# A change to a kernel

A Trainium2 kernel in Tile. Each change is traced through the code before it is run; then its result is given, and at the end why.

## The inputs

From the reference program:

~~~python
kernel_name = 'mk_gnn_resnorm_d2_gnn_r8_e5a633'
~~~

The reference program's inputs, by name, type and shape:

~~~text
x: float32 [6250, 256]
src: int32 [100000]
dst: int32 [100000]
L0_gnn_weight: float32 [512, 256]
L0_gnn_bias: float32 [256]
L1_gnn_W_gc: float32 [256, 256]
L1_gnn_b_gc: float32 [256]
L1_gnn_W_res: float32 [256, 256]
L1_gnn_b_res: float32 [256]
L1_gnn_Wg: float32 [256, 64]
L1_gnn_bg: float32 [64]
L1_gnn_w1: float32 [64, 256, 512]
L1_gnn_b1: float32 [64, 512]
L1_gnn_w2: float32 [64, 512, 256]
L1_gnn_b2: float32 [64, 256]
L1_gnn_gamma: float32 [256]
L1_gnn_beta: float32 [256]
~~~

## The kernel

This version passes the check below. Parts that the changes do not touch are left out, as marked.

~~~python
from contextlib import ExitStack
import concourse.bass as bass
import concourse.tile as tile
from concourse import mybir
from concourse.bass import ds
from concourse.masks import make_identity
from concourse._compat import with_exitstack
F32 = mybir.dt.float32
F16 = mybir.dt.float16
BF16 = mybir.dt.bfloat16
I32 = mybir.dt.int32
AF = mybir.ActivationFunctionType
OP = mybir.AluOpType
AX = mybir.AxisListType
PSUM = bass.MemoryType.PSUM
DRAM = bass.MemoryType.DRAM
P = 128
N = 6250
D = 256
E = 100000
H = 512
NEXP = 64
CAP = 1024
EPS = 1e-5
NT = (N + P - 1) // P
NCH = (E + P - 1) // P
ETAIL = E - (NCH - 1) * P
NPAD = NT * P
DENSE = 8 * P
DCH = 308
DWIN = 10
DMAXG = 8
AWIN = 512
# ... lines 34 to 41 stand in the diff
OUTSIDE = float(1 << 20)
def rows(t):
    return min(P, N - t * P)
def edge_groups(c0, c1, width, most):
    groups = []
    while c0 < c1:
        g = 1
        while g < min(most, c1 - c0):
            e0, e1 = c0 * P, (c0 + g + 1) * P
            per = E * E / (2.0 * N * e1)
            if N * (e1 / E) ** 2 - N * (e0 / E) ** 2 + 1 + 5 * (e1 - e0) ** 0.5 / per > width:
                break
            g += 1
        groups.append((c0, g))
# ... lines 56 to 60 left out
def gnn_moe_kernel(
    ctx: ExitStack,
# ... lines 63 to 78 left out
    L1_gnn_b2,
# ... lines 80 to 82 left out
):
    nc = tc.nc
    def inclusive_sums(pool, start, n, tag):
        cur, step = start, 1
        while step < n:
            nxt = pool.tile([P, n], F32, name=f"{tag}_{step}")
            nc.vector.tensor_copy(nxt[:, :step], cur[:, :step])
            nc.vector.tensor_add(nxt[:, step:], cur[:, step:], cur[:, : n - step])
            cur, step = nxt, 2 * step
        return cur
    def ceil_div_p(pool, res, v, shape, tag):
        i = pool.tile(shape, I32, name=f"{tag}_i")
        nc.vector.tensor_scalar(i, v, float(P - 1), None, op0=OP.add)
        nc.vector.tensor_single_scalar(i, i, 7, op=OP.arith_shift_right)
        nc.vector.tensor_copy(res, i)
    dram = ctx.enter_context(tc.tile_pool(name="dram", bufs=1, space=DRAM))
    const = ctx.enter_context(tc.tile_pool(name="const", bufs=1))
# ... lines 100 to 107 stand in the diff
    nc.gpsimd.iota(iota_p, pattern=[[0, 1]], base=0, channel_multiplier=1,
                   allow_small_or_imprecise_dtypes=True)
    iota_row = const.tile([P, P], F32, name="iota_row")
    nc.gpsimd.iota(iota_row, pattern=[[1, P]], base=0, channel_multiplier=0,
                   allow_small_or_imprecise_dtypes=True)
    eps_col = const.tile([P, 1], F32, name="eps_col")
    nc.vector.memset(eps_col, EPS)
    ones = const.tile([P, P], F32, name="ones")
    nc.vector.memset(ones, 1.0)
    def bcast_row(v, n, tag):
        t = const.tile([P, n], F32, name=tag)
        nc.sync.dma_start(t, bass.AP(tensor=v.tensor, offset=v.offset, ap=[[0, P], [1, n]]))
# ... lines 120 to 126 stand in the diff
    rsq_in = gp.tile([P, NT], F32, name="rsq_in")
    with ExitStack() as gctx:
        ep = gctx.enter_context(tc.tile_pool(name="ep", bufs=1))
        src_i = ep.tile([P, NCH], I32, name="src_i")
        nc.sync.dma_start(src_i, src_t)
        iota_win = ep.tile([P, AWIN], F32, name="iota_win")
        nc.gpsimd.iota(iota_win, pattern=[[1, AWIN]], base=0, channel_multiplier=0,
                       allow_small_or_imprecise_dtypes=True)
        iota_h = ep.tile([P, DWIN * NT], F16, name="iota_h")
        nc.vector.tensor_copy(iota_h, iota_win[:, : DWIN * NT])
        iota_bf = ep.tile([P, P], BF16, name="iota_bf")
        nc.vector.tensor_copy(iota_bf, iota_row)
        ones_bf = ep.tile([P, 1], BF16, name="ones_bf")
# ... lines 140 to 145 left out
        base_i = ep.tile([1, ng], I32, name="base_i")
        wlo = ep.tile([P, ng], F32, name="wlo")
        whi = ep.tile([P, ng], F32, name="whi")
        extra = ep.tile([1, 1], I32, name="extra")
        with tc.tile_pool(name="pl", bufs=1) as pl, tc.tile_pool(name="pps", bufs=1, space=PSUM) as pps:
            dst_i = pl.tile([P, NCH], I32, name="dst_i")
# ... lines 152 to 155 left out
            nc.vector.tensor_scalar(top, ones, iota_p, None, op0=OP.is_gt)
# ... lines 157 to 163 left out
            base = pl.tile([P, NCH], F32, name="base")
            groups = DGRP + GGRP
            i = 0
            while i < len(groups):
# ... lines 168 to 173 left out
                nc.vector.tensor_copy(base[:, run].rearrange("p (n g) -> p n g", g=g),
                                      gv[:, :, 0:1].to_broadcast([P, n, g]))
                i += n
            nc.vector.tensor_scalar_min(base[:, :DCH], base[:, :DCH], float(DENSE - DWIN))
            gbase = pl.tile([P, ng], F32, name="gbase")
            i = 0
            while i < ng:
# ... lines 181 to 184 left out
                nc.vector.tensor_copy(gbase[:, i : i + n],
                                      base[:, c0 : c0 + n * g].rearrange("p (n g) -> p g n", g=g)[:, 0, :])
                i += n
            nc.vector.tensor_copy(base_i, gbase[0:1, :])
            wdst = pl.tile([P, ng], I32, name="wdst")
            nc.vector.tensor_scalar(wdst, gbase, iota_p, None, op0=OP.add)
            wtmp = pl.tile([P, ng], I32, name="wtmp")
            nc.vector.tensor_single_scalar(wtmp, wdst, 7, op=OP.arith_shift_right)
            nc.vector.tensor_copy(whi, wtmp)
            nc.vector.tensor_single_scalar(wtmp, wdst, P - 1, op=OP.bitwise_and)
            nc.vector.tensor_copy(wlo, wtmp)
            nc.vector.tensor_sub(rel, dst_f, base)
            out_w = pl.tile([P, NCH], F32, name="out_w")
            nc.vector.tensor_scalar(out_w[:, :DCH], rel[:, :DCH], float(DWIN), None, op0=OP.is_ge)
            nc.vector.tensor_scalar(out_w[:, DCH:], rel[:, DCH:], float(P), None, op0=OP.is_ge)
            nc.vector.scalar_tensor_tensor(out_w, rel, 0.0, out_w, op0=OP.is_lt, op1=OP.add)
            real = pl.tile([P, 1], F32, name="real")
            nc.vector.tensor_scalar(real, iota_p, float(ETAIL), None, op0=OP.is_lt)
            nc.vector.tensor_mul(out_w[:, NCH - 1 :], out_w[:, NCH - 1 :], real)
            bad = pl.tile([P, 1], F32, name="bad")
            nc.vector.tensor_reduce(bad, out_w, AX.X, OP.max)
# ... lines 206 to 209 left out
            nc.vector.tensor_scalar(extra, any_bad[0:1, :], float(NCH), None, op0=OP.mult)
            nc.vector.tensor_scalar(any_bad, any_bad, OUTSIDE, None, op0=OP.mult)
            hi_i = pl.tile([P, NCH], I32, name="hi_i")
            nc.vector.tensor_single_scalar(hi_i, src_i, 7, op=OP.arith_shift_right)
            nc.vector.tensor_copy(hi, hi_i)
            lo_i = pl.tile([P, NCH], I32, name="lo_i")
            nc.vector.tensor_single_scalar(lo_i, src_i, P - 1, op=OP.bitwise_and)
            nc.vector.tensor_copy(lo, lo_i)
            nc.vector.scalar_tensor_tensor(rel[:, :DCH], hi[:, :DCH], float(DWIN), rel[:, :DCH],
                                           op0=OP.mult, op1=OP.add)
            nc.vector.tensor_scalar(rel, rel, any_bad, None, op0=OP.add)
            nc.vector.tensor_scalar(real, real, -OUTSIDE, OUTSIDE, op0=OP.mult, op1=OP.add)
            nc.vector.tensor_add(hi[:, NCH - 1 :], hi[:, NCH - 1 :], real)
            nc.vector.tensor_scalar(nrel, rel[:, DCH:], -1.0, None, op0=OP.mult)
        adj_pool = gctx.enter_context(tc.tile_pool(name="adj_pool", bufs=1))
        adj = adj_pool.tile([P, NT, DENSE], BF16, name="adj")
        nc.gpsimd.memset(adj.rearrange("p t d -> p (t d)").bitcast(F32), 0.0)
        nc.vector.memset(acc, 0.0)
# ... lines 228 to 238 stand in the diff
                st = c.enter_context(tc.tile_pool(name="st", bufs=1))
                ohp = c.enter_context(tc.tile_pool(name="ohp", bufs=4))
                ohg = c.enter_context(tc.tile_pool(name="ohg", bufs=8))
                wk = c.enter_context(tc.tile_pool(name="wkg", bufs=2))
                ps1 = c.enter_context(tc.tile_pool(name="ps1", bufs=1, space=PSUM))
                ps2 = c.enter_context(tc.tile_pool(name="ps2", bufs=2, space=PSUM))
                nbuf = 8
                bufs = [st.tile([P, width], F32, name=f"rows{i}") for i in range(nbuf)]
                if build:
                    for b in bufs:
                        nc.vector.memset(b[:, D:], 1.0)
                    pdeg = ps1.tile([P, NT], F32, name="pdeg")
                def later(queue, wait, fn):
                    queue.append([wait, fn])
                def tick(queue):
                    for item in queue:
                        item[0] -= 1
                    while queue and queue[0][0] <= 0:
                        queue.pop(0)[1]()
                def window_rows(ch):
                    oh = ohg.tile([P, P], F32, name="oh")
                    if build:
                        nc.scalar.activation(oh, iota_row, AF.Abs, bias=nrel[:, ch - DCH : ch - DCH + 1])
                        nc.scalar.activation(oh, oh, AF.Relu, bias=ones[:, 0:1], scale=-1.0)
                    else:
                        nc.vector.tensor_scalar(oh, iota_row, rel[:, ch : ch + 1], None, op0=OP.is_equal)
                    return oh
                def gathered():
                    ahead = 4
                    ready = [window_rows(DCH + i) for i in range(ahead)]
                    queue = []
                    for j, (c0, g) in enumerate(GGRP, start=len(DGRP)):
                        po = ps2.tile([P, width], F32, name="po")
                        for ch in range(c0, c0 + g):
                            r = bufs[ch % nbuf]
                            nc.gpsimd.indirect_dma_start(
                                out=r[:, :D], out_offset=None, in_=table,
                                in_offset=bass.IndirectOffsetOnAxis(ap=src_i[:, ch : ch + 1], axis=0))
                            if ch + ahead < NCH:
                                ready.append(window_rows(ch + ahead))
                            nc.tensor.matmul(po, ready.pop(0), r, start=(ch == c0), stop=(ch == c0 + g - 1))
                            if ch == c0 + g - 1:
                                finish(queue, po, j)
# ... lines 282 to 286 left out
                def finish(queue, po, j):
                    sums = wk.tile([P, width], F32, name="sums")
                    nc.scalar.copy(sums, po)
                    pt = ps1.tile([P, 2, P], F32, name="pt")
                    def turn():
                        for h in range(2):
                            nc.tensor.transpose(pt[:, h, :], sums[:, h * P : (h + 1) * P], ident)
                        if build:
                            ohw = ohp.tile([P, P], F32, name="ohw")
                            nc.vector.tensor_scalar(ohw, iota_row, wlo[:, j : j + 1], None, op0=OP.is_equal)
                            ohn = ohp.tile([P, NT], F32, name="ohn")
                            nc.vector.tensor_scalar(ohn, iota_row[:, :NT], whi[:, j : j + 1], sums[:, D:],
                                                    op0=OP.is_equal, op1=OP.mult)
                            later(queue, 2, lambda: nc.tensor.matmul(pdeg, ohw, ohn, start=(j == len(DGRP)),
                                                                     stop=(j == ng - 1)))
                    def add():
                        b = nc.vector.value_load(base_i[0:1, j : j + 1], min_val=0, max_val=N - 1)
                        a = acc[:, :, ds(b, P)]
                        nc.vector.tensor_add(a, a, pt)
                    later(queue, 3, turn)
                    later(queue, 5, add)
                def counts():
                    with tc.tile_pool(name="psa", bufs=3, space=PSUM) as psa,                             tc.tile_pool(name="psh", bufs=1, space=PSUM) as psh:
# ... lines 310 to 312 left out
                        for j, (c0, g) in enumerate(DGRP):
# ... lines 314 to 327 left out
                        def add(j, pa):
# ... lines 329 to 331 left out
                        ahead = 2
                        ready = [part(o[0], o[1] is not None) for o in order[:ahead]]
                        for i, (ch, j, first, last) in enumerate(order):
                            if i + ahead < NCH:
                                ready.append(part(order[i + ahead][0], order[i + ahead][1] is not None))
                            ohl, ohh, oha = ready.pop(0)
                            nc.tensor.matmul(ph, ohl, ohh, start=(i == 0), stop=(i == NCH - 1))
                            if j is not None:
# ... lines 340 to 342 left out
                                if last:
                                    later(queue, 3, lambda j=j, pa=pa: add(j, pa))
# ... lines 345 to 349 left out
                def dense():
                    nw = DENSE // AWIN
                    with tc.tile_pool(name="psd", bufs=1, space=PSUM) as psd:
                        pd = [[psd.tile([P, AWIN], F32, name=f"pd{h}{w}") for w in range(nw)] for h in range(2)]
                        def split(t):
# ... lines 355 to 358 left out
                            nc.scalar.copy(x3[:, 0, :], xt)
                            nc.vector.tensor_sub(rest, xt, x3[:, 0, :])
                            nc.scalar.copy(x3[:, 1, :], rest)
# ... lines 362 to 378 left out
                    if build:
                        nt = DENSE // P
                        row = st.tile([1, DENSE], F32, name="row")
                        with tc.tile_pool(name="psg", bufs=1, space=PSUM) as psg:
                            pg = [psg.tile([1, AWIN], F32, name=f"pg{w}") for w in range(nw)]
                            for t in range(NT):
                                for w in range(nw):
                                    nc.tensor.matmul(pg[w], ones_bf, adj[:, t, w * AWIN : (w + 1) * AWIN],
# ... lines 387 to 389 left out
                            for w in range(nw):
                                nc.vector.tensor_copy(row[:, w * AWIN : (w + 1) * AWIN], pg[w])
                            pc = psg.tile([P, nt], F32, name="pc")
                            for t in range(nt):
                                nc.tensor.matmul(pc[:, t : t + 1], row[:, t * P : (t + 1) * P], ones[0:1, 0:1],
                                                 start=True, stop=True)
                            nc.vector.memset(deg[:, nt:], 0.0)
                            nc.vector.tensor_copy(deg[:, :nt], pc)
                            yield 1.0
                def beside():
                    if build:
                        yield from counts()
                    yield from dense()
                load = 49 * 3 + 2.4 + ((DCH + (NCH - DCH) * 0.4 + 23) if build else 0)
                done = 0.0
                side = beside()
                pace = load / (NCH - DCH - 6)
                with tc.manual_schedule(engines={mybir.EngineType.PE, mybir.EngineType.DVE,
                                                 mybir.EngineType.Activation}):
# ... lines 409 to 415 stand in the diff
                        pass
                    if build:
                        nc.vector.tensor_add(deg, deg, pdeg)
            n_extra = nc.values_load(extra[0:1, 0:1], min_val=0, max_val=NCH)
            with ExitStack() as c:
                wk = c.enter_context(tc.tile_pool(name="wkx", bufs=2))
                ps = c.enter_context(tc.tile_pool(name="psx", bufs=2, space=PSUM))
                with tc.For_i(0, n_extra, 1) as ch:
                    si = wk.tile([P, 1], I32, name="si")
                    nc.vector.tensor_copy(si, src_i[:, ds(ch, 1)])
                    di = wk.tile([P, 1], I32, name="di")
                    nc.sync.dma_start(di, dst_t[:, ds(ch, 1)])
                    to = wk.tile([P, 1], F32, name="to")
                    nc.vector.tensor_copy(to, di)
                    r = wk.tile([P, D], F32, name="r")
                    nc.gpsimd.indirect_dma_start(out=r, out_offset=None, in_=table,
                                                 in_offset=bass.IndirectOffsetOnAxis(ap=si[:, 0:1], axis=0))
                    for w0_ in range(0, NPAD, AWIN):
                        w = min(AWIN, NPAD - w0_)
                        tw = wk.tile([P, 1], F32, name="tw")
                        nc.vector.tensor_scalar(tw, to, float(-w0_), None, op0=OP.add)
                        oh = wk.tile([P, AWIN], F32, name="ohx")
                        nc.vector.tensor_scalar(oh[:, :w], iota_win[:, :w], tw, None, op0=OP.is_equal)
                        px = ps.tile([P, 2, AWIN], F32, name="px")
# ... lines 440 to 443 left out
                        if build:
                            pc = ps.tile([P, AWIN // P], F32, name="pc")
# ... lines 446 to 452 left out
        with ExitStack() as c:
            w1p = c.enter_context(tc.tile_pool(name="w1p", bufs=1))
            wk = c.enter_context(tc.tile_pool(name="wk", bufs=2))
            ps = c.enter_context(tc.tile_pool(name="psc", bufs=2, space=PSUM))
# ... lines 457 to 459 left out
            for t, v in ((bias0_b, L0_gnn_bias), (bxx_b, L1_gnn_b_gc), (bxx2, L1_gnn_b_res)):
                nc.scalar.dma_start(t, bass.AP(tensor=v.tensor, offset=v.offset, ap=[[0, P], [1, D]]))
# ... lines 462 to 476 left out
            for t in range(NT):
                row = slice(t * P, (t + 1) * P)
                xt = wk.tile([P, D], F32, name="xt")
                nc.scalar.dma_start(xt, x[row, :])
                tt = wk.tile([P, 2, P], F32, name="tt")
                nc.sync.dma_start(tt, xtv[:, :, row])
                xb = wk.tile([P, D], F32, name="xb")
                nc.gpsimd.tensor_add(xb, xt, bias0_b)
                po = ps.tile([P, 2, D], F32, name="po")
                for k in range(2):
                    nc.tensor.matmul(po[:, 0, :], tt[:, k, :], w0[:, k, :], start=(k == 0), stop=(k == 1))
                for k in range(2):
                    nc.tensor.matmul(po[:, 1, :], acc[:, k, row], w0[:, 2 + k, :], start=(k == 0), stop=(k == 1))
                nc.gpsimd.memset(acc[:, :, row], 0.0)
                ag = wk.tile([P, D], F32, name="ag")
                nc.scalar.activation(ag, po[:, 1, :], AF.Copy, scale=rdeg[:, t : t + 1])
                o = wk.tile([P, D], F32, name="o")
                nc.vector.tensor_add(o, ag, po[:, 0, :])
# ... lines 495 to 501 left out
                nc.vector.scalar_tensor_tensor(z, o, rn, xb, op0=OP.mult, op1=OP.add)
# ... lines 503 to 507 left out
                nc.scalar.activation(sd, mv[:, 1:2], AF.Sqrt, bias=eps_col)
                nc.vector.reciprocal(sd, sd)
                x1 = wk.tile([P, D], F32, name="x1")
                nc.vector.tensor_scalar(x1, z, mv[:, 0:1], sd, op0=OP.subtract, op1=OP.mult)
                nc.scalar.dma_start(x1_rows[row, :], x1)
                hh = wk.tile([P, D], F32, name="hh")
                nc.scalar.activation(hh, x1, AF.Copy, scale=rsq_out[:, t : t + 1])
                nc.sync.dma_start(h_rows[row, :], hh)
                pt2 = ps.tile([P, 2, P], F32, name="pt2")
                for k in range(2):
                    nc.tensor.transpose(pt2[:, k, :], x1[:, k * P : (k + 1) * P], ident)
                t2 = wk.tile([P, 2, P], F32, name="t2")
                nc.scalar.copy(t2, pt2)
                pr = ps.tile([P, D], F32, name="pr")
# ... lines 522 to 525 left out
                nc.sync.dma_start(xx_rows[row, :], xr)
            nc.gpsimd.memset(acc[:, :, NPAD:], 0.0)
        edge_pass(h_rows, False)
        assert not fills
    xx_pool = ctx.enter_context(tc.tile_pool(name="xx_pool", bufs=1))
    xx_all = xx_pool.tile([P, NT, D], F32, name="xx_all")
    with ExitStack() as c:
        wk = c.enter_context(tc.tile_pool(name="wke", bufs=4))
        ps = c.enter_context(tc.tile_pool(name="pse", bufs=3, space=PSUM))
        wgc = wk.tile([P, 2, D], F32, name="wgc")
        nc.scalar.dma_start(wgc, L1_gnn_W_gc.rearrange("(k p) n -> p k n", p=P))
        for t in range(NT):
            row = slice(t * P, (t + 1) * P)
            xr = wk.tile([P, D], F32, name="xr")
            nc.scalar.dma_start(xr, xx_rows[row, :])
            pg = ps.tile([P, D], F32, name="pg")
# ... lines 542 to 565 stand in the diff
        nc.sync.dma_start(bg_b, bass.AP(tensor=L1_gnn_bg.tensor, offset=L1_gnn_bg.offset, ap=[[0, P], [1, NEXP]]))
        b1s = rp.tile([NEXP, H], F32, name="b1s")
        nc.sync.dma_start(b1s, L1_gnn_b1)
        lg = rp.tile([P, NT, NEXP], F32, name="lg")
        nc.vector.memset(lg[:, NT - 1, :], 0.0)
        for t in range(NT):
            n = rows(t)
            pt = ps.tile([P, 2, P], F32, name="pt")
            for k in range(2):
                nc.tensor.transpose(pt[:, k, :n], xx_all[:n, t, k * P : (k + 1) * P], ident[:n, :n])
            xt = wk.tile([P, 2, P], F32, name="xt")
            nc.scalar.copy(xt[:, :, :n], pt[:, :, :n])
            pl = ps.tile([P, NEXP], F32, name="pl")
            for k in range(2):
                nc.tensor.matmul(pl[:n], xt[:, k, :n], wg[:, k, :], start=(k == 0), stop=(k == 1))
            nc.vector.tensor_add(lg[:n, t, :], pl[:n], bg_b[:n])
        sh = [P, NT, NEXP]
        enum = rp.tile([P, NEXP], F32, name="enum")
        nc.vector.tensor_scalar(enum, iota_row[:, :NEXP], float(-NEXP), None, op0=OP.add)
        live = rp.tile([P, 1], F32, name="live")
# ... lines 586 to 598 stand in the diff
        for sel in (sel1, sel2):
            nc.vector.tensor_scalar(sel[:, NT - 1, :], sel[:, NT - 1, :], live, None, op0=OP.mult)
        both = rp.tile(sh, BF16, name="both")
        nc.vector.tensor_add(both, sel1, sel2)
        ex = rp.tile([P, NT], F32, name="ex")
        nc.vector.tensor_sub(ex, top[:, 1, :], top[:, 0, :])
        nc.scalar.activation(ex, ex, AF.Exp)
        nc.vector.tensor_scalar(gate1, ex, 1.0, None, op0=OP.add)
        nc.vector.reciprocal(gate1, gate1)
        nc.vector.tensor_mul(gate2, gate1, ex)
        upper = rp.tile([P, P], BF16, name="upper")
        nc.vector.tensor_scalar(upper, iota_row, iota_p, None, op0=OP.is_gt)
        ones_bf = rp.tile([P, P], BF16, name="ones_bf")
        nc.vector.memset(ones_bf, 1.0)
        rank = rp.tile(sh, F32, name="rank")
        base = rp.tile([P, NT + 1, NEXP], F32, name="base")
        nc.vector.memset(base[:, 0, :], 0.0)
        for t0 in range(0, NT, RB):
            blk = slice(t0, t0 + RB)
            pb = ps.tile([P, RB, NEXP], F32, name="pb")
            nc.tensor.matmul(pb, upper, both[:, blk, :], start=True, stop=True)
            ptot = ps.tile([P, RB, NEXP], F32, name="ptot")
            nc.tensor.matmul(ptot, ones_bf, both[:, blk, :], start=True, stop=True)
            for t in range(RB):
                nc.vector.tensor_add(base[:, t0 + t + 1, :], base[:, t0 + t, :], ptot[:, t, :])
            nc.vector.tensor_add(rank[:, blk, :], pb, base[:, blk, :])
        kept = rp.tile([P, NEXP], F32, name="kept")
        nc.vector.tensor_scalar_min(kept, base[:, NT, :], float(CAP))
        nblk = rp.tile([P, NEXP], F32, name="nblk")
        ceil_div_p(rp, nblk, kept, [P, NEXP], "nblk")
        units = rp.tile([P, 2, NEXP], F32, name="units")
        half = rp.tile([P, NEXP], I32, name="half")
        nc.vector.tensor_copy(half, nblk)
        nc.vector.tensor_single_scalar(half, half, 1, op=OP.arith_shift_right)
# ... lines 633 to 677 stand in the diff
            nc.vector.tensor_scalar(le, upto[k], iota_p, None, op0=OP.is_le)
# ... lines 679 to 689 stand in the diff
            for hc in range(4):
                nc.tensor.matmul(pb1[:, hc, :], b1v[:, hc, :], ebt, start=True, stop=True)
            nc.vector.tensor_copy(b1c[:, k, :, :], pb1)
    n_more = [nc.values_load(more[0:1, k : k + 1], min_val=0, max_val=m)
# ... lines 694 to 707 stand in the diff
            for c in range(2):
                nc.tensor.transpose(pt[:, c, h, :], xv[:, h, c, :], ident)
        xt = wk.tile([P, 2, nh, P], F32, name=f"xt{k}")
        nc.vector.tensor_copy(xt, pt[:, :, :nh, :])
        ph = ps.tile([P, 4, 2, P], F32, name="ph")
        h1 = wk.tile([P, 4, nh, P], F32, name=f"h1{k}")
        if k == 0:
            w1m = w1t.rearrange("p (k m c) -> p k c m", k=2, c=4)
            for hc in range(4):
                for c in range(2):
                    nc.tensor.matmul(ph[:, hc], w1m[:, c, hc, :], xt[:, c], start=(c == 0), stop=(c == 1))
            pre = [ph[:, hc] for hc in range(4)]
        else:
            phf = ph.rearrange("p c h m -> p (c h m)")
            for c in range(2):
                nc.tensor.matmul(phf[:, :H], xt[:, c, 0, :], w1t[:, c * H : (c + 1) * H],
                                 start=(c == 0), stop=(c == 1))
            hr = wk.tile([P, H], F32, name="hr")
            nc.vector.tensor_copy(hr, phf[:, :H])
            hv = hr.rearrange("p (m c) -> p c m", c=4)
            pre = [phf[:, H + hc * P : H + (hc + 1) * P] for hc in range(4)]
            for hc in range(4):
                nc.tensor.transpose(pre[hc], hv[:, hc, :], ident)
        for hc in range(4):
            nc.scalar.activation(h1[:, hc].rearrange("p h m -> p (h m)"),
                                 pre[hc].rearrange("p h m -> p (h m)") if k == 0 else pre[hc],
                                 AF.Gelu, bias=bias(hc))
        ob = wk.tile([P, nh, D], F32, name=f"ob{k}")
        for h in range(nh):
# ... lines 737 to 761 stand in the diff
        ps = c.enter_context(tc.tile_pool(name="psf", bufs=2, space=PSUM))
        pacc = c.enter_context(tc.tile_pool(name="pacc", bufs=1, space=PSUM))
# ... lines 764 to 790 stand in the diff
        spread = pacc.tile([P, D], F32, name="spread")
        for t in range(NT):
            n = rows(t)
            yt = xx_all[:n, t, :]
            nc.vector.tensor_sub(yt, yt, mean[:n])
            sq = wk.tile([P, D], F32, name="sq")
            nc.scalar.activation(sq[:n], yt, AF.Square)
            nc.tensor.matmul(spread, ones[:n], sq[:n], start=(t == 0), stop=(t == NT - 1))
        gain = fp.tile([P, D], F32, name="gain")
        nc.scalar.activation(gain, spread, AF.Sqrt, bias=eps_col, scale=1.0 / N)
        nc.vector.reciprocal(gain, gain)
        nc.vector.tensor_mul(gain, gain, gamma_b)
        for t in range(NT):
            n = rows(t)
# ... lines 805 to 808 left out
            nc.vector.tensor_mul(z[:n], xx_all[:n, t, :], gain[:n])
# ... lines 810 to 815 left out
            nc.scalar.activation(sd[:n], mv[:n, 1:2], AF.Sqrt, bias=eps_col[:n])
            nc.vector.reciprocal(sd[:n], sd[:n])
            nb = wk.tile([P, 1], F32, name="nb")
            nc.vector.scalar_tensor_tensor(nb[:n], mv[:n, 0:1], -1.0, sd[:n], op0=OP.mult, op1=OP.mult)
            o = wk.tile([P, D], F32, name="o")
            nc.scalar.activation(o[:n], z[:n], AF.Identity, bias=nb[:n], scale=sd[:n])
            nc.sync.dma_start(out[t * P : t * P + n, :], o[:n])
_INS = ["L0_gnn_weight", "L0_gnn_bias", "L1_gnn_W_gc", "L1_gnn_b_gc", "L1_gnn_W_res", "L1_gnn_b_res", "L1_gnn_Wg",
        "L1_gnn_bg", "L1_gnn_w1", "L1_gnn_b1", "L1_gnn_w2", "L1_gnn_b2", "L1_gnn_gamma", "L1_gnn_beta"]
_OUTS = [((N, D), "float32")]
def kernel(**inputs):
# ... lines 827 to 833 left out
    x = _np.pad(_np.asarray(inputs["x"]), ((0, NPAD - N), (0, 0)), mode="edge")
    laid = [("x", x), ("x_t", x.T)]
    for name, fill in (("src", 0), ("dst", -1)):
        v = _np.pad(_np.asarray(inputs[name]), (0, NCH * P - E), constant_values=fill)
        laid.append((name + "_t", v.reshape(NCH, P).T))
    laid += [(name, inputs[name]) for name in _INS]
    for name, v in laid:
        a = _np.ascontiguousarray(v)
        arrays[f"in_{name}_dram"] = a
        args.append(nc.dram_tensor(f"in_{name}_dram", a.shape, _mybir.dt.from_np(a.dtype), kind="ExternalInput").ap())
    for i, (shape, dtype) in enumerate(_OUTS):
        dt = _mybir.dt.from_np(_np.dtype(dtype))
        args.append(nc.dram_tensor(f"out_{i}_dram", shape, dt, kind="ExternalOutput").ap())
# ... lines 847 to 849 left out
    got = tuple(r.results[0][f"out_{i}_dram"] for i in range(len(_OUTS)))
    return got[0]
~~~

## The check

Each version is built for the chip and then run in the instruction-level simulator with its race detector on. The run must end, and the outputs must be finite and agree with the reference within bounds. A version can fail by a data race, a semaphore race, a deadlock, NaN or inf, wrong values, a read of memory that it has not written, or a refusal by the build. The simulator fills memory that was never written with NaN and refuses most reads of bytes that still belong to an earlier tile. Tile gives a tile its slot at its first write; tiles of one tag take their slots in the order in which the code first writes them, while other ready work may be reordered; a deadlock over slots is found when the kernel is built.

## Change 1, to the kernel above

~~~diff
--- before.py
+++ after.py
@@ -34,8 +34,8 @@
 NACC = NPAD + P
 WROWS = 2 * P
 NWIDE = NEXP + (2 * N - NEXP * (P + 1)) // WROWS
-NARROW0 = NWIDE * WROWS
-NSLOT = NARROW0 + NEXP * P
+BPE = CAP // P
+NBLK = NEXP * BPE
 WSTATIC = 28
 NSTATIC = 44
 RB = 7
@@ -100,8 +100,8 @@
     h_rows = dram.tile([NPAD, D], F32, name="h_rows")
     x1_rows = dram.tile([NPAD, D], F32, name="x1_rows")
     xx_rows = dram.tile([NPAD, D], F32, name="xx_rows")
-    disp = dram.tile([NSLOT, D], F32, name="disp")
-    ffn = dram.tile([NSLOT, D], F32, name="ffn")
+    xx_tok = dram.tile([NPAD, D], F32, name="xx_tok")
+    core = dram.tile([2 * NPAD, D], F32, name="core")
     ident = const.tile([P, P], F32, name="ident")
     make_identity(nc, ident)
     iota_p = const.tile([P, 1], F32, name="iota_p")
@@ -120,7 +120,8 @@
         return t
     beta_b = bcast_row(L1_gnn_beta, D, "beta_b")
     gamma_b = bcast_row(L1_gnn_gamma, D, "gamma_b")
-    gp = ctx.enter_context(tc.tile_pool(name="gp", bufs=1))
+    gpctx = ExitStack()
+    gp = gpctx.enter_context(tc.tile_pool(name="gp", bufs=1, side="right"))
     acc = gp.tile([P, 2, NACC], F32, name="acc")
     deg = gp.tile([P, NT], F32, name="deg")
     hist = gp.tile([P, NT], F32, name="hist")
@@ -228,11 +229,8 @@
         zero = ep.tile([P, D], F32, name="zero")
         nc.vector.memset(zero, 0.0)
         fills = []
-        for v in (disp, ffn):
-            dv = v.rearrange("(p r) d -> p r d", p=P)
-            step = 14
-            for r0 in range(0, NSLOT // P, step):
-                fills.append(dv[:, r0 : min(r0 + step, NSLOT // P), :])
+        cv = core.rearrange("(p r) d -> p r d", p=P)
+        fills = [cv[:, r0 : r0 + 14, :] for r0 in range(0, 2 * NT, 14)]
         def edge_pass(table, build):
             width = D + 1 if build else D
             with ExitStack() as c:
@@ -409,7 +407,7 @@
                     for i, _ in enumerate(gathered()):
                         while done < (i + 1) * pace:
                             done += next(side, load)
-                        if not build and i % 11 == 5 and fills:
+                        if not build and i % 40 == 20 and fills:
                             v = fills.pop(0)
                             nc.scalar.dma_start(v, zero[:, None, :].to_broadcast([P, v.shape[1], D]))
                     for _ in side:
@@ -542,24 +540,24 @@
             for k in range(2):
                 nc.tensor.matmul(pg, acc[:, k, row], wgc[:, k, :], start=(k == 0), stop=(k == 1))
             nc.vector.scalar_tensor_tensor(xx_all[:, t, :], pg, rsq_in[:, t : t + 1], xr, op0=OP.mult, op1=OP.add)
+            nc.sync.dma_start(xx_tok[row, :], xx_all[:, t, :])
+    gpctx.close()
     route = ctx.enter_context(tc.tile_pool(name="route", bufs=1))
     sel1 = route.tile([P, NT, NEXP], BF16, name="sel1")
     sel2 = route.tile([P, NT, NEXP], BF16, name="sel2")
     gate1 = route.tile([P, NT], F32, name="gate1")
     gate2 = route.tile([P, NT], F32, name="gate2")
-    put1 = route.tile([P, NT], I32, name="put1")
-    put2 = route.tile([P, NT], I32, name="put2")
-    get1 = route.tile([P, NT], I32, name="get1")
-    get2 = route.tile([P, NT], I32, name="get2")
+    take = route.tile([P, NBLK], I32, name="take")
+    give = route.tile([P, NBLK], I32, name="give")
     unit_exp = route.tile([1, 2, P], I32, name="unit_exp")
+    unit_blk = route.tile([1, 2, P], I32, name="unit_blk")
     b1c = route.tile([P, 2, 4, P], F32, name="b1c")
     more = route.tile([1, 2], I32, name="more")
-    b2s = route.tile([NEXP, D], F32, name="b2s")
-    nc.scalar.dma_start(b2s, L1_gnn_b2)
     with ExitStack() as c:
         rp = c.enter_context(tc.tile_pool(name="rp", bufs=1))
         wk = c.enter_context(tc.tile_pool(name="wkr", bufs=3))
-        ps = c.enter_context(tc.tile_pool(name="psr", bufs=2, space=PSUM))
+        pt_pool = c.enter_context(tc.tile_pool(name="pst", bufs=1, space=PSUM))
+        ps = c.enter_context(tc.tile_pool(name="psr", bufs=1, space=PSUM))
         wg = rp.tile([P, 2, NEXP], F32, name="wg")
         nc.sync.dma_start(wg, L1_gnn_Wg.rearrange("(k p) n -> p k n", p=P))
         bg_b = rp.tile([P, NEXP], F32, name="bg_b")
@@ -586,13 +584,13 @@
         nc.vector.tensor_scalar(live, iota_p, float(rows(NT - 1)), None, op0=OP.is_lt)
         tmp = rp.tile(sh, F32, name="tmp")
         top = rp.tile([P, 2, NT], F32, name="top")
-        at = rp.tile([P, NT], F32, name="at")
+        at = rp.tile([P, 2, NT], F32, name="at")
         for s, sel in enumerate((sel1, sel2)):
             nc.vector.tensor_reduce(top[:, s, :], lg, AX.X, OP.max)
             nc.vector.tensor_tensor(tmp, lg, top[:, s, :, None].to_broadcast(sh), op=OP.is_equal)
             nc.vector.tensor_mul(tmp, tmp, enum[:, None, :].to_broadcast(sh))
-            nc.vector.tensor_reduce(at, tmp, AX.X, OP.min)
-            nc.vector.tensor_tensor(sel, enum[:, None, :].to_broadcast(sh), at[:, :, None].to_broadcast(sh),
+            nc.vector.tensor_reduce(at[:, s, :], tmp, AX.X, OP.min)
+            nc.vector.tensor_tensor(sel, enum[:, None, :].to_broadcast(sh), at[:, s, :, None].to_broadcast(sh),
                                     op=OP.is_equal)
             if s == 0:
                 nc.vector.scalar_tensor_tensor(lg, sel, -1e30, lg, op0=OP.mult, op1=OP.add)
@@ -633,45 +631,63 @@
         nc.vector.tensor_copy(units[:, 0, :], half)
         nc.vector.scalar_tensor_tensor(units[:, 1, :], units[:, 0, :], -2.0, nblk, op0=OP.mult, op1=OP.add)
         upto = [inclusive_sums(rp, units[:, k, :], NEXP, f"upto{k}") for k in range(2)]
-        begin = rp.tile([P, NEXP], F32, name="begin")
-        nc.vector.tensor_sub(begin, upto[0], units[:, 0, :])
-        nc.vector.tensor_scalar(begin, begin, float(WROWS), None, op0=OP.mult)
-        wrows = rp.tile([P, NEXP], F32, name="wrows")
-        nc.vector.tensor_scalar(wrows, units[:, 0, :], float(WROWS), None, op0=OP.mult)
-        move = rp.tile([P, NEXP], F32, name="move")
-        nc.vector.tensor_sub(move, upto[1], units[:, 1, :])
-        nc.vector.tensor_scalar(move, move, float(P), float(NARROW0), op0=OP.mult, op1=OP.add)
-        nc.vector.tensor_sub(move, move, wrows)
-        nc.vector.tensor_sub(move, move, begin)
+        place = rp.tile([P, 2, NEXP], F32, name="place")
+        nc.vector.tensor_sub(place[:, 0, :], upto[0], units[:, 0, :])
+        nc.vector.tensor_scalar(place[:, 0, :], place[:, 0, :], -2.0, None, op0=OP.mult)
+        nc.vector.tensor_scalar(place[:, 1, :], units[:, 0, :], 2.0, None, op0=OP.mult)
+        for k in range(2):
+            nc.vector.scalar_tensor_tensor(place[:, k, :], iota_row[:, :NEXP], float(BPE), place[:, k, :],
+                                           op0=OP.mult, op1=OP.add)
         for k, done in enumerate((WSTATIC, NSTATIC)):
             nc.vector.tensor_scalar(more[:, k : k + 1], upto[k][0:1, NEXP - 1 : NEXP], float(-done), 0.0,
                                     op0=OP.add, op1=OP.max)
-        nc.vector.tensor_tensor(tmp, rank, wrows[:, None, :].to_broadcast(sh), op=OP.is_ge)
-        nc.vector.tensor_mul(tmp, tmp, move[:, None, :].to_broadcast(sh))
-        full = rp.tile(sh, F32, name="full")
-        nc.vector.tensor_scalar(full, rank, float(CAP), OUTSIDE, op0=OP.is_ge, op1=OP.mult)
-        nc.vector.tensor_add(rank, rank, begin[:, None, :].to_broadcast(sh))
-        nc.vector.tensor_add(rank, rank, tmp)
-        nc.vector.tensor_add(rank, rank, full)
+        nc.vector.tensor_scalar(live, live, -OUTSIDE, OUTSIDE, op0=OP.mult, op1=OP.add)
+        iota_b = rp.tile([P, NBLK], F16, name="iota_b")
+        nc.gpsimd.iota(iota_b, pattern=[[1, NBLK]], base=0, channel_multiplier=0,
+                       allow_small_or_imprecise_dtypes=True)
+        iota_l = rp.tile([P, P], BF16, name="iota_l")
+        nc.vector.tensor_copy(iota_l, iota_row)
+        twice = rp.tile([P, 2], F32, name="twice")
+        for s in range(2):
+            nc.vector.tensor_scalar(twice[:, s : s + 1], iota_p, 2.0, float(s + 1), op0=OP.mult, op1=OP.add)
         slot = rp.tile([P, NT], F32, name="slot")
-        fits = rp.tile([P, NT], F32, name="fits")
-        for sel, gate, put, get in ((sel1, gate1, put1, get1), (sel2, gate2, put2, get2)):
+        si = rp.tile([P, NT], I32, name="si")
+        sj = rp.tile([P, NT], I32, name="sj")
+        row_of = rp.tile([P, 2, NT], F32, name="row_of")
+        blk_of = rp.tile([P, 2, NT], F32, name="blk_of")
+        for s, sel in enumerate((sel1, sel2)):
             nc.vector.tensor_mul(tmp, rank, sel)
             nc.vector.tensor_reduce(slot, tmp, AX.X, OP.add)
-            nc.vector.tensor_copy(put, slot)
-            nc.vector.tensor_scalar(get, slot, float(NSLOT - 1), None, op0=OP.min)
-            nc.vector.tensor_scalar(fits, slot, float(NSLOT), None, op0=OP.is_lt)
-            nc.vector.tensor_mul(gate, gate, fits)
-        puts = []
+            nc.vector.tensor_copy(si, slot)
+            nc.vector.tensor_single_scalar(sj, si, 7, op=OP.arith_shift_right)
+            nc.vector.tensor_copy(blk_of[:, s, :], sj)
+            nc.vector.tensor_single_scalar(sj, si, P - 1, op=OP.bitwise_and)
+            nc.vector.tensor_copy(row_of[:, s, :], sj)
+            nc.vector.tensor_scalar(slot, slot, float(CAP), OUTSIDE, op0=OP.is_ge, op1=OP.mult)
+            nc.vector.tensor_add(blk_of[:, s, :], blk_of[:, s, :], slot)
+            nc.vector.tensor_scalar(slot, at[:, s, :], float(NEXP), float(BPE), op0=OP.add, op1=OP.mult)
+            nc.vector.tensor_add(blk_of[:, s, :], blk_of[:, s, :], slot)
+            nc.vector.tensor_add(blk_of[:, s, NT - 1 :], blk_of[:, s, NT - 1 :], live)
+        pw = [pt_pool.tile([P, NBLK], F32, name=f"pw{i}") for i in range(2)]
         for t in range(NT):
-            n = rows(t)
-            for put in (put1, put2):
-                i = nc.gpsimd.indirect_dma_start(
-                    out=disp, out_offset=bass.IndirectOffsetOnAxis(ap=put[:n, t : t + 1], axis=0),
-                    in_=xx_all[:n, t, :], in_offset=None, bounds_check=NSLOT - 1, oob_is_err=False)
-                for o in puts:
-                    tc.declare_no_dep(i.ins, o.ins, reason="each token of each expert has a row of its own")
-                puts.append(i)
+            for s in range(2):
+                blk = wk.tile([P, NBLK], BF16, name="blk")
+                nc.vector.tensor_scalar(blk, iota_b, blk_of[:, s, t : t + 1], None, op0=OP.is_equal)
+                rw = wk.tile([P, 2, P], BF16, name="rw")
+                r = row_of[:, s, t : t + 1]
+                nc.vector.tensor_scalar(rw[:, 0, :], iota_l, r, twice[:, s : s + 1], op0=OP.is_equal, op1=OP.mult)
+                nc.gpsimd.tensor_scalar(rw[:, 1, :], iota_l, r, float(t), op0=OP.is_equal, op1=OP.mult)
+                for i in range(2):
+                    nc.tensor.matmul(pw[i], rw[:, i, :], blk, start=(t == 0 and s == 0),
+                                     stop=(t == NT - 1 and s == 1))
+        which = rp.tile([P, NBLK], F32, name="which")
+        nc.vector.tensor_scalar(which, pw[1], float(2 * P), -1.0, op0=OP.mult, op1=OP.add)
+        nc.vector.tensor_add(which, which, pw[0])
+        nc.vector.tensor_scalar_max(take, which, 0.0)
+        nc.vector.tensor_single_scalar(take, take, 1, op=OP.arith_shift_right)
+        none = rp.tile([P, NBLK], F32, name="none")
+        nc.vector.tensor_scalar(none, which, 0.0, OUTSIDE, op0=OP.is_lt, op1=OP.mult)
+        nc.vector.tensor_add(give, which, none)
         b1v = b1s.rearrange("e (m c) -> e c m", c=4)
         for k in range(2):
             le = wk.tile([P, NEXP], F32, name="le")
@@ -679,11 +695,20 @@
             eb = wk.tile([P, 1], F32, name="eb")
             nc.vector.tensor_reduce(eb, le, AX.X, OP.add)
             nc.vector.tensor_scalar_min(eb, eb, float(NEXP - 1))
-            pe = ps.tile([P, 2, P], F32, name="pt")
+            pe = ps.tile([P, 3, P], F32, name="pt")
             nc.tensor.transpose(pe[:1, 0, :], eb, ident)
             nc.vector.tensor_copy(unit_exp[:, k, :], pe[:1, 0, :])
             nc.vector.tensor_scalar(le, iota_row[:, :NEXP], eb, None, op0=OP.is_equal)
+            ub = wk.tile([P, NEXP], F32, name="ub")
+            nc.vector.tensor_mul(ub, le, place[:, k, :])
+            fb = wk.tile([P, 1], F32, name="fb")
+            nc.vector.tensor_reduce(fb, ub, AX.X, OP.add)
+            if k == 0:
+                nc.vector.scalar_tensor_tensor(fb, iota_p, 2.0, fb, op0=OP.mult, op1=OP.add)
+            nc.vector.tensor_scalar(fb, fb, 0.0, float(NBLK - 2 + k), op0=OP.max, op1=OP.min)
             nc.tensor.transpose(pe[:NEXP, 1, :], le, ident)
+            nc.tensor.transpose(pe[:1, 2, :], fb, ident)
+            nc.vector.tensor_copy(unit_blk[:, k, :], pe[:1, 2, :])
             ebt = wk.tile([NEXP, P], F32, name="ebt")
             nc.vector.tensor_copy(ebt, pe[:NEXP, 1, :])
             pb1 = ps.tile([P, 4, P], F32, name="pb")
@@ -694,14 +719,25 @@
               for k, m in enumerate((NWIDE - WSTATIC, NEXP - NSTATIC))]
     w1v = L1_gnn_w1.rearrange("e (p k) h -> e p (k h)", p=P)
     w2v = L1_gnn_w2.rearrange("e (p k) d -> e p (k d)", p=P)
-    def unit(k, wp, wk, ps, e, row, bias):
+    gives = []
+    def fetch(k, wp, wk, e, b):
         nh = 2 - k
         w1t = wp.tile([P, 2 * H], F32, name="w1t")
         nc.sync.dma_start(w1t, w1v[ds(e, 1)].rearrange("o p f -> (o p) f"))
         w2t = wp.tile([P, 4 * D], F32, name="w2t")
         nc.sync.dma_start(w2t, w2v[ds(e, 1)].rearrange("o p f -> (o p) f"))
+        b2b = wp.tile([P, D], F32, name="b2b")
+        nc.sync.dma_start(b2b, L1_gnn_b2[ds(e, 1), :].to_broadcast([P, D]))
+        ix = wk.tile([P, 2, nh], I32, name=f"ix{k}")
+        nc.gpsimd.tensor_copy(ix[:, 0, :], take[:, ds(b, nh)])
+        nc.gpsimd.tensor_copy(ix[:, 1, :], give[:, ds(b, nh)])
         xb = wk.tile([P, nh, D], F32, name=f"xb{k}")
-        nc.scalar.dma_start(xb, disp[ds(row, nh * P), :].rearrange("(h p) d -> p h d", p=P))
+        for h in range(nh):
+            nc.gpsimd.indirect_dma_start(out=xb[:, h, :], out_offset=None, in_=xx_tok,
+                                         in_offset=bass.IndirectOffsetOnAxis(ap=ix[:, 0, h : h + 1], axis=0))
+        return w1t, w2t, b2b, ix, xb
+    def unit(k, wk, ps, w1t, w2t, b2b, ix, xb, bias):
+        nh = 2 - k
         pt = ps.tile([P, 2, 2, P], F32, name="pt")
         xv = xb.rearrange("p h (m c) -> p h c m", c=2)
         for h in range(nh):
@@ -737,25 +773,39 @@
             po = ps.tile([P, D], F32, name="po")
             for hc in range(4):
                 nc.tensor.matmul(po, h1[:, hc, h, :], w2t[:, hc * D : (hc + 1) * D], start=(hc == 0), stop=(hc == 3))
-            nc.vector.tensor_copy(ob[:, h, :], po)
-        nc.gpsimd.dma_start(ffn[ds(row, nh * P), :].rearrange("(h p) d -> p h d", p=P), ob)
+            nc.vector.tensor_add(ob[:, h, :], po, b2b)
+            i = nc.gpsimd.indirect_dma_start(
+                out=core, out_offset=bass.IndirectOffsetOnAxis(ap=ix[:, 1, h : h + 1], axis=0),
+                in_=ob[:, h, :], in_offset=None, bounds_check=2 * N - 1, oob_is_err=False)
+            for o in gives:
+                tc.declare_no_dep(i.ins, o.ins, reason="each choice of each token has a row of its own")
+            gives.append(i)
     with ExitStack() as c:
         wp = c.enter_context(tc.tile_pool(name="wp", bufs=4))
+        gk = c.enter_context(tc.tile_pool(name="gkm", bufs=5))
         wk = c.enter_context(tc.tile_pool(name="wkm", bufs=3))
         ps = c.enter_context(tc.tile_pool(name="psm", bufs=2, space=PSUM))
-        with tc.manual_schedule(engines={mybir.EngineType.SP}):
-            for k, done in enumerate((WSTATIC, NSTATIC)):
-                for u in range(done):
+        todo = [(k, u) for k, n in enumerate((WSTATIC, NSTATIC)) for u in range(n)]
+        ahead = 3
+        with tc.manual_schedule(engines={mybir.EngineType.SP, mybir.EngineType.Pool}):
+            got = []
+            for i in range(len(todo) + ahead):
+                if i < len(todo):
+                    k, u = todo[i]
                     e = nc.sync.value_load(unit_exp[0:1, k, u : u + 1], min_val=0, max_val=NEXP - 1)
-                    unit(k, wp, wk, ps, e, u * WROWS if k == 0 else NARROW0 + u * P,
-                         lambda hc, k=k, u=u: b1c[:, k, hc, u : u + 1])
+                    b = nc.gpsimd.value_load(unit_blk[0:1, k, u : u + 1], min_val=0, max_val=NBLK - 2 + k)
+                    got.append(fetch(k, wp, gk, e, b))
+                if i >= ahead:
+                    k, u = todo[i - ahead]
+                    unit(k, wk, ps, *got.pop(0), lambda hc, k=k, u=u: b1c[:, k, hc, u : u + 1])
         for k, done in enumerate((WSTATIC, NSTATIC)):
+            gives.clear()
             with tc.For_i(0, n_more[k], 1) as i:
                 e = nc.sync.value_load(unit_exp[0:1, k, ds(i + done, 1)], min_val=0, max_val=NEXP - 1)
+                b = nc.gpsimd.value_load(unit_blk[0:1, k, ds(i + done, 1)], min_val=0, max_val=NBLK - 2 + k)
                 bu = wk.tile([P, 4], F32, name="bu")
                 nc.vector.tensor_copy(bu, b1c[:, k, :, ds(i + done, 1)].rearrange("p c o -> p (c o)"))
-                row = (i + done) * WROWS if k == 0 else (i + done) * P + NARROW0
-                unit(k, wp, wk, ps, e, row, lambda hc: bu[:, hc : hc + 1])
+                unit(k, wk, ps, *fetch(k, wp, gk, e, b), lambda hc: bu[:, hc : hc + 1])
     with ExitStack() as c:
         fp = c.enter_context(tc.tile_pool(name="fp", bufs=1))
         wk = c.enter_context(tc.tile_pool(name="wkf", bufs=4))
@@ -764,27 +814,11 @@
         total = pacc.tile([P, D], F32, name="total")
         for t in range(NT):
             n = rows(t)
-            y = []
-            for s, get in enumerate((get1, get2)):
-                ys = wk.tile([P, D], F32, name=f"y{s}")
-                nc.gpsimd.indirect_dma_start(
-                    out=ys[:n], out_offset=None, in_=ffn,
-                    in_offset=bass.IndirectOffsetOnAxis(ap=get[:n, t : t + 1], axis=0))
-                y.append(ys)
-            g = wk.tile([P, NEXP], F32, name="g")
-            nc.vector.tensor_scalar(g[:n], sel1[:n, t, :], gate1[:n, t : t + 1], None, op0=OP.mult)
-            nc.vector.scalar_tensor_tensor(g[:n], sel2[:n, t, :], gate2[:n, t : t + 1], g[:n],
-                                           op0=OP.mult, op1=OP.add)
-            pg = ps.tile([NEXP, P], F32, name="pg")
-            nc.tensor.transpose(pg[:, :n], g[:n], ident[:n, :n])
-            gt = wk.tile([NEXP, P], F32, name="gt")
-            nc.scalar.copy(gt[:, :n], pg[:, :n])
-            pb = ps.tile([P, D], F32, name="pb")
-            nc.tensor.matmul(pb[:n], gt[:, :n], b2s, start=True, stop=True)
+            ys = wk.tile([P, 2, D], F32, name="ys")
+            nc.sync.dma_start(ys[:n], core[2 * t * P : 2 * (t * P + n), :].rearrange("(p s) d -> p s d", s=2))
             yt = xx_all[:n, t, :]
-            nc.vector.tensor_add(yt, yt, pb[:n])
-            for ys, gate in zip(y, (gate1, gate2)):
-                nc.vector.scalar_tensor_tensor(yt, ys[:n], gate[:n, t : t + 1], yt, op0=OP.mult, op1=OP.add)
+            for s, gate in enumerate((gate1, gate2)):
+                nc.vector.scalar_tensor_tensor(yt, ys[:n, s, :], gate[:n, t : t + 1], yt, op0=OP.mult, op1=OP.add)
             nc.tensor.matmul(total, ones[:n], yt, start=(t == 0), stop=(t == NT - 1))
         mean = fp.tile([P, D], F32, name="mean")
         nc.vector.tensor_scalar(mean, total, 1.0 / N, None, op0=OP.mult)
~~~

### Trace

1. The hunks in order.
   - Constants: `NARROW0`/`NSLOT` give way to `BPE = CAP // P` and `NBLK = NEXP * BPE`.
   - DRAM: `disp`, `ffn` become `xx_tok` [NPAD, D] and `core` [2*NPAD, D].
   - `gp` moves to `side="right"` and is closed early.
   - Fills: only `core`, popped at `i % 40 == 20`.
   - `xx_tok` gets a store per tile.
   - `route`: `take`, `give`, `unit_blk`; PSUM pools `pst`, `psr`, both bufs=1.
   - `at` becomes [P, 2, NT].
   - Slot arithmetic becomes `place`, `blk_of`, `row_of`, and matmuls into `pw`.
   - Unit tables gain `fb`; `pe` becomes [P,3,P].
   - `unit` splits into `fetch` and `unit`; output scatters into `core`.
   - The unit loop gains lookahead 3, pool `gkm`, and Pool in manual order.
   - The final pass reads `core` directly.

2. Numbers. CAP 1024 gives BPE 8 and NBLK 512. NT is 49, NPAD 6272. `core` has 12544 rows, 98 per partition, so `range(0, 98, 14)` gives seven exact [P,14,D] fills. Does `assert not fills` still hold? The old code needed 32 fills at i = 5 + 11n, so `gathered()` yields at least 347 times there. The new one needs i = 20 … 260, fewer. The fills cover every row of `core`.

3. Lifetime of `gp`. `gpctx.close()` stands after the loop that last uses `acc` and `rsq_in`. Printed later code names neither those nor `deg` or `hist`. Pools opened after `gp` live on the other side, and only `gp` is printed with `side="right"`. The new large tiles (among them `take`, `give`, `which`, `none` at 2048 B, `iota_b` 1024 B) are far below the 51200 B that `acc` releases; `full` and `b2s` also vanish.

4. Routing PSUM. `pw0`, `pw1` are [P,512] F32, 2048 B, one bank each. `psr` has tags `pt` (3*128*4 = 1536 B), `pl`, `pb` (448*4 or 2048 B), `ptot`: four banks. Six in all. Do the two accumulations disturb each other? `start=(t == 0 and s == 0)` clears a bank's bits, but each `pw[i]` owns its bank, and transposes go to `pt`. No matmul from another group lands there.

5. Code values. `twice` is 2p+s+1, at most 2*127+2 = 256, and every integer up to 256 is exact in BF16. t reaches 48. `iota_b` in F16 counts to 511, exact. Each matmul sums tokens: `pw[0][row, blk]` = 2p+s+1 and `pw[1]` = t at the token's slot. `which` = 256t - 1 + 2p+s+1 = 2(128t+p)+s. For t=0, p=0, s=0 it is 0; the last real token gives 2*6249+1 = 12499 = 2N-1. An empty slot gives -1: `take` becomes 0, and `give` becomes 2^20-1, above `bounds_check=2 * N - 1`. Each DVE instruction reads only one of the `pw` tiles.

6. Padding and overflow. The dead rows of tile 48 have `sel` zero, so slot 0; could they claim a real slot? `live` is turned into 0/OUTSIDE only after the `sel` loop used it, and is added to `blk_of[:, s, NT - 1 :]`, so no `iota_b` entry matches. Ranks from 1024 up get OUTSIDE as well. Their `core` rows stay zero from the fills, so the removed `fits` is replaced; the bias now sits inside `ob`, which was never written for them. `at` is index-64, and `(at + 64) * 8` is the expert's first block.

7. Unit blocks. `place[:,0]` is 8e - 2*(exclusive wide count); adding 2*unit gives 8e + 2*(unit's position). `place[:,1]` is 8e + 2*wide, the leftover block. Clamps at 510 and 511 keep `ds(b, nh)` inside 512. `le` is the one-hot when `ub` reads it. All three `pe` slices that are read have been transposed into.

8. Spare static units. If an expert total were below 28 or 44, a spare unit points at expert 63 past its counted wide blocks, or at its leftover block. That can repeat a row of expert 63, with `declare_no_dep` between the scatters. Expert, weights and inputs are the same, so both writes carry equal values. Whether spares exist depends on routing counts that are not printed; as a race this remains possible, not shown.

9. `fetch`. `ix` is copied by Pool from `take`/`give` at a Pool register, partition by partition, and SBUF only. The gather reads `xx_tok`, whose NPAD rows were all stored; indices stay below 6250. `b2b` broadcasts one row of `L1_gnn_b2` at the SP register. `tensor_add(ob[:, h, :], po, b2b)` has one PSUM input. The Trainium skill's DMA page says DMAs on one queue are not ordered and that a dependent DMA needs a completion wait. Tile supplies that between fill, scatter and final `core` read; only scatter pairs are exempted.

10. Lookahead slots. Trip 0 fetches unit 0; trip 3 fetches unit 3, then runs unit 0. Trip 4 fetches unit 4 into the fifth `w1t`, needing unit 0, already issued in trip 3: four buffers suffice. Pool in trip 4 runs gather 4, then scatter 1; `xb`/`ix` have five slots. Scatter 1 waits on compute of unit 1, whose inputs precede it on Pool and SP. The last trip, 74, only drains unit 71. No cycle forms. In `For_i`, fetch is directly followed by unit.

11. Routing loop. `rw` halves are written by DVE and Pool, SBUF only, and both precede the matmuls reading them; `wkr` rotates three slots. Pool's `tensor_scalar` takes BF16 input, an F32 column and an immediate.

12. Final pass. `core[2*t*P : 2*(t*P+n)]` as "(p s) d" puts token p, choice s at row 2p+s, matching `which`. For t=48, n=106, the end is row 12500. `xx_all` is changed after its `xx_tok` store, a tracked hazard. Leftover `psf` may hold no tile in printed lines; harmless to data.

13. No certain fault emerges. The riskiest new access is the unordered scatter into `core`; distinct `which` values per real slot, and the bounds check for empty ones, close it apart from the spare units. The forecast is a pass, with some doubt about builder rules and spares.

Verdict before the run: it passes the check (chance of passing: 77 in 100).

### Result

The version failed with a data race.

~~~text
RaceCondition: Single-core race (core 0)
WRITE(core_64) without proper synchronization with prior op WRITE(core_64) that updates DMASW3_49 to 2304, but this WRITE only waited on DMASW3_49 >= 2288. Both are SDMA packets (numbered per (queue, engine) ring, over the whole run, in the order their producers registered them): prior is packet #1145 on SWDGE queue 0 (qPoolDynamic) engine 0; current is packet #1146 on SWDGE queue 0 (qPoolDynamic) engine 0: same ring (engine 0), but no packet from #1145 up to (not including) #1146 carries DMB or WB, and a bit on the later packet itself orders nothing before it. Remedy: DMB or WB on the earlier [cut]
Prior Instruction I-26636 :  PL DMACopy wait:S[DVE_49]>=4209 out=[dt.float32@core_64_set:[[256, 12544], [1, 256]]] in=[dt.float32@ob1_26627_set:[[256, 128], [1, 256]], dt.int32@ix1_26452_set+1:[[2, 128], [1, 1]], R[Pool_val_12499_26634]] queue=qPoolDynamic mode=Copy oob_is_err=False cce_op=AluOpType.bypass single_packet=False ant_dge_precooked=False  update:S[DMASW3_49]+=16
Current Instruction I-26665 :  PL DMACopy wait:S[DVE_49]>=4212 out=[dt.float32@core_64_set:[[256, 12544], [1, 256]]] in=[dt.float32@ob1_26656_set:[[256, 128], [1, 256]], dt.int32@ix1_26512_set+1:[[2, 128], [1, 1]], R[Pool_val_12499_26663]] queue=qPoolDynamic mode=Copy oob_is_err=False cce_op=AluOpType.bypass single_packet=False ant_dge_precooked=False  update:S[DMASW4_49]+=16
~~~

## Trying a fix

Step 8 found it. Prior I-26636 (`ob1_26627`, `DMASW3_49`) and current I-26665 (`ob1_26656`, `DMASW4_49`) are narrow scatters into `core_64`, on consecutive semaphores with no gather between: the drain, where spares sit. Spares need a block naming no row; the message's remedy is cut.

~~~diff
--- before.py
+++ after.py
@@ -548,6 +548,6 @@
     gate1 = route.tile([P, NT], F32, name="gate1")
     gate2 = route.tile([P, NT], F32, name="gate2")
-    take = route.tile([P, NBLK], I32, name="take")
-    give = route.tile([P, NBLK], I32, name="give")
+    take = route.tile([P, NBLK + 2], I32, name="take")
+    give = route.tile([P, NBLK + 2], I32, name="give")
     unit_exp = route.tile([1, 2, P], I32, name="unit_exp")
     unit_blk = route.tile([1, 2, P], I32, name="unit_blk")
@@ -681,10 +681,11 @@
                     nc.tensor.matmul(pw[i], rw[:, i, :], blk, start=(t == 0 and s == 0),
                                      stop=(t == NT - 1 and s == 1))
-        which = rp.tile([P, NBLK], F32, name="which")
-        nc.vector.tensor_scalar(which, pw[1], float(2 * P), -1.0, op0=OP.mult, op1=OP.add)
-        nc.vector.tensor_add(which, which, pw[0])
+        which = rp.tile([P, NBLK + 2], F32, name="which")
+        nc.vector.memset(which[:, NBLK:], -1.0)
+        nc.vector.tensor_scalar(which[:, :NBLK], pw[1], float(2 * P), -1.0, op0=OP.mult, op1=OP.add)
+        nc.vector.tensor_add(which[:, :NBLK], which[:, :NBLK], pw[0])
         nc.vector.tensor_scalar_max(take, which, 0.0)
         nc.vector.tensor_single_scalar(take, take, 1, op=OP.arith_shift_right)
-        none = rp.tile([P, NBLK], F32, name="none")
+        none = rp.tile([P, NBLK + 2], F32, name="none")
         nc.vector.tensor_scalar(none, which, 0.0, OUTSIDE, op0=OP.is_lt, op1=OP.mult)
         nc.vector.tensor_add(give, which, none)
@@ -706,5 +707,8 @@
             if k == 0:
                 nc.vector.scalar_tensor_tensor(fb, iota_p, 2.0, fb, op0=OP.mult, op1=OP.add)
-            nc.vector.tensor_scalar(fb, fb, 0.0, float(NBLK - 2 + k), op0=OP.max, op1=OP.min)
+            spare = wk.tile([P, 1], F32, name="spare")
+            nc.vector.tensor_scalar(spare, iota_p, upto[k][:, NEXP - 1 : NEXP], OUTSIDE, op0=OP.is_ge, op1=OP.mult)
+            nc.vector.tensor_add(fb, fb, spare)
+            nc.vector.tensor_scalar(fb, fb, 0.0, float(NBLK), op0=OP.max, op1=OP.min)
             nc.tensor.transpose(pe[:NEXP, 1, :], le, ident)
             nc.tensor.transpose(pe[:1, 2, :], fb, ident)
@@ -794,5 +798,5 @@
                     k, u = todo[i]
                     e = nc.sync.value_load(unit_exp[0:1, k, u : u + 1], min_val=0, max_val=NEXP - 1)
-                    b = nc.gpsimd.value_load(unit_blk[0:1, k, u : u + 1], min_val=0, max_val=NBLK - 2 + k)
+                    b = nc.gpsimd.value_load(unit_blk[0:1, k, u : u + 1], min_val=0, max_val=NBLK)
                     got.append(fetch(k, wp, gk, e, b))
                 if i >= ahead:
@@ -803,5 +807,5 @@
             with tc.For_i(0, n_more[k], 1) as i:
                 e = nc.sync.value_load(unit_exp[0:1, k, ds(i + done, 1)], min_val=0, max_val=NEXP - 1)
-                b = nc.gpsimd.value_load(unit_blk[0:1, k, ds(i + done, 1)], min_val=0, max_val=NBLK - 2 + k)
+                b = nc.gpsimd.value_load(unit_blk[0:1, k, ds(i + done, 1)], min_val=0, max_val=NBLK)
                 bu = wk.tile([P, 4], F32, name="bu")
                 nc.vector.tensor_copy(bu, b1c[:, k, :, ds(i + done, 1)].rearrange("p c o -> p (c o)"))
~~~

Each spare unit, wide or narrow, now reads block 512 (and 513): `take` 0 gathers a finite row, and `give` 2^20-1 fails the bounds check, so nothing is written to `core`. Real units keep their distinct blocks, at most 511. The added columns cost 8 bytes in each of four tiles. The remaining risks are a scatter whose rows are all out of bounds, and a hidden second race around the loops; both look smaller than the fault removed. Chance of passing: 85 in 100.

The patched version passed the check.

The run confirms that parking spare units on the added columns removes the race (not run on a chip). It does not show which units collided; that the pair sits in the drain is inferred from the semaphore numbers. The patch cures the fault: real units keep their blocks, `declare_no_dep` stays, and no wait was added. Spare units still load, compute and issue scatters. The wide half of the patch was not tested alone.

## Why change 1 failed

The rule is the reason that the code gives for its exemption: "each choice of each token has a row of its own". It has to hold for spare units too. Before the change each unit stored to rows set by its own number in `ffn`, with Tile's tracking in force.

The DMA page of the Trainium skill says that nothing orders two such DMAs. For a repeat of one narrow block, though, weights, bias and tokens are equal, so by the code either write leaves the same bytes: only the checker objects (not run on a chip).

The trace in hindsight. Step 8 reached the place and then let it go: "Expert, weights and inputs are the same, so both writes carry equal values" and "as a race this remains possible, not shown". The check fails two unordered writes whatever their values, so equality closed nothing; step 13 left "the spare units" open and still forecast a pass.

The printed code showed that spares were foreseen: `op0=OP.add, op1=OP.max` in `more`, and the clamp of `eb`. Whether the drawn routing leaves spares, and how many blocks of expert 63 hold tokens, was not printed, so certainty was not available, but 77 was too high.

Step 8's equality is also too wide: a spare wide unit can cover the leftover block through the other `k` branch, whose matmul layout differs, so exact bits are not shown there. The step also leaves out the clamp of `fb`: where expert 63 fills all eight blocks, every narrow spare is sent back to block 511 and every wide spare to blocks 510 and 511, which a real wide unit writes. The counts in steps 2, 4, 5 and 10 hold. The patched version leaves them as they are, apart from two more columns in `take`, `give`, `which` and `none`.

To carry over. When output moves from rows owned by a unit number to rows looked up by data, trace what the padding units beyond the real count look up, and test every `declare_no_dep` reason against them; equal values do not excuse unordered writes in this check.
